# A change to a kernel

A Trainium2 kernel in Tile. Each change is traced through the code before it is run; then its result is given, and at the end why.

## The inputs

From the reference program:

~~~python
kernel_name = 'mk_hybrid_d2_jaxref_r8_ca6d5e'
~~~

The reference program's inputs, by name, type and shape:

~~~text
L0_attn_a_X: float32 [16, 256, 128]
L0_attn_a_W_q: float32 [128, 256]
L0_attn_a_W_k: float32 [128, 256]
L0_attn_a_W_v: float32 [128, 256]
L0_attn_a_W_o: float32 [256, 128]
L0_attn_a_lambda_q1: float32 [8, 16]
L0_attn_a_lambda_k1: float32 [8, 16]
L0_attn_a_lambda_q2: float32 [8, 16]
L0_attn_a_lambda_k2: float32 [8, 16]
L0_attn_a_rms_scale: float32 [32]
L0_attn_b_Wq: float32 [128, 128]
L0_attn_b_Wk: float32 [128, 128]
L0_attn_b_Wv: float32 [128, 128]
L0_attn_b_Wo: float32 [128, 128]
L0_ffn_gate_w: float32 [128, 8]
L0_ffn_gate_b: float32 [8]
L0_ffn_sh_w1: float32 [128, 512]
L0_ffn_sh_b1: float32 [512]
L0_ffn_sh_w2: float32 [512, 128]
L0_ffn_sh_b2: float32 [128]
L0_ffn_ew1: float32 [8, 128, 512]
L0_ffn_eb1: float32 [8, 512]
L0_ffn_ew2: float32 [8, 512, 128]
L0_ffn_eb2: float32 [8, 128]
L1_attn_a_Wq: float32 [128, 128]
L1_attn_a_bq: float32 [128]
L1_attn_a_Wk: float32 [128, 128]
L1_attn_a_bk: float32 [128]
L1_attn_a_Wv: float32 [128, 128]
L1_attn_a_bv: float32 [128]
L1_attn_b_gamma1: float32 [128]
L1_attn_b_W_in: float32 [384, 128]
L1_attn_b_conv_w: float32 [192, 1, 4]
L1_attn_b_conv_b: float32 [192]
L1_attn_b_W_gates: float32 [384, 192]
L1_attn_b_b_gates: float32 [384]
L1_attn_b_forget_base: float32 [192]
L1_attn_b_W_out: float32 [128, 192]
L1_attn_b_gamma2: float32 [128]
L1_attn_b_W_grow: float32 [512, 128]
L1_attn_b_W_shrink: float32 [128, 256]
L1_ffn_norm1_w: float32 [128]
L1_ffn_norm2_w: float32 [128]
L1_ffn_wq: float32 [128, 128]
L1_ffn_wk: float32 [128, 128]
L1_ffn_wv: float32 [128, 128]
L1_ffn_wo: float32 [128, 128]
L1_ffn_router_w: float32 [128, 8]
L1_ffn_sh_gate: float32 [128, 256]
L1_ffn_sh_up: float32 [128, 256]
L1_ffn_sh_down: float32 [256, 128]
L1_ffn_e_gate: float32 [8, 128, 256]
L1_ffn_e_up: float32 [8, 128, 256]
L1_ffn_e_down: float32 [8, 256, 128]
~~~

## The kernel

This version passes the check below. Parts that the changes do not touch are left out, as marked.

~~~python
import heapq
import math
from contextlib import ExitStack
import concourse.bass as bass
import concourse.tile as tile
from concourse import mybir
from concourse.masks import make_identity
from concourse._compat import with_exitstack
F32 = mybir.dt.float32
F16 = mybir.dt.float16
I32 = mybir.dt.int32
AF = mybir.ActivationFunctionType
ALU = mybir.AluOpType
AX = mybir.AxisListType
PSUM = bass.MemoryType.PSUM
DRAM = bass.MemoryType.DRAM
P = 128
SHARE = dict(wgt="wqkv_d", wqkv_f="wqkv_b", wo_f="wo_b", gus1="w1s0", ds1="w2s0", win="wqkv_s")
NPAIR = 8
GROUPS = ((0, 1, 2), (3, 4, 5), (6, 7))
E = 8
NT = [4 * len(g) for g in GROUPS]
MT = [2 * n + E - 1 for n in NT]
NTX, MTX = max(NT), max(MT)
WS = 64.0
IWS = 1.0 / WS
NEG = -60000.0
HC = 96
class Clock:
    SETS = {AF.Gelu: 1, AF.Sqrt: 2, AF.Ln: 3}
    def __init__(self, nc):
        self.nc = nc
        self.n = 0
        self.free = {}
        self.tiles = {}
        self.rings = {}
        self.hw = 0.0
        self.set = 0
        self.last = 0.0
    def tile(self, t, tag, bufs):
        r = self.rings.setdefault(tag, [])
        r.append(t.name)
        w = 0.0
        if len(r) > bufs:
            o = self.tiles.get(r.pop(0))
            if o:
                w = max(o)
        self.tiles[t.name] = [w, 0.0]
        return t
    def ready(self, t):
        return self.tiles.get(t.name, (0.0, 0.0))[0]
    @staticmethod
    def size(ap):
        n = 1
        for st, k in ap.ap[1:]:
            n *= k
        return n
    def feed(self):
        ins = self.nc.cur_bb.bb.instructions
# ... lines 60 to 65 stand in the diff
        wr = [a for a in x.outs if hasattr(a, "bass_ap")]
        if not wr:
            return
        out = wr[0]
        t = 0.0
        for a in rd:
            q = self.tiles.get(a.bass_ap.tensor.name)
            if q:
                t = max(t, q[0])
        for a in wr:
            q = self.tiles.get(a.bass_ap.tensor.name)
            if q:
                t = max(t, q[1] if op == "Matmult" else max(q))
        n = self.size(out)
        s = max(t + 60.0, self.free.get(e, 0.0))
        if op == "Matmult":
            d = max(n, 64) * (4 if rd[0].dtype == F32 else 1) / 2.4
            if out.ap[0][1] <= 32:
                d *= 0.3
            end, self.free[e] = s + d + 60, s + d
            self.dur = d
        elif "DMA" in op or "Dma" in op:
            if e == mybir.EngineType.Pool:
                self.free[e] = s + 1040
                end = s + 3000
            else:
                s = max(t, self.hw)
                self.hw = s + (625 if "Transpose" in op else 450)
                end = self.hw + 1500 + n * out.ap[0][1] * (2 if out.dtype == F16 else 4) / 250.0
        else:
            if e == mybir.EngineType.Activation:
                d = 60 + 0.84 * n + 100 * (len(rd) - 1)
                f = self.SETS.get(getattr(x, "func", None), 0)
                if f != self.set:
                    d += 1280
                    self.set = f
            elif e == mybir.EngineType.Pool:
                d = 150 + 2.1 * n if op == "TensorTensor" else 60 + 1.04 * n
            else:
                m = max([self.size(a) for a in rd] + [n])
                d = 65 + 1.04 * m * (0.3 if out.dtype == F16 and all(a.dtype == F16 for a in rd[:1]) and len(rd) < 3 else 1)
            end = self.free[e] = s + d
            self.dur = d
        self.last = end
        for a in rd:
            q = self.tiles.setdefault(a.bass_ap.tensor.name, [0.0, 0.0])
            q[1] = max(q[1], end)
        for a in wr:
            q = self.tiles.setdefault(a.bass_ap.tensor.name, [0.0, 0.0])
            q[0] = max(q[0], end)
class Pool:
    def __init__(self, pool, clock, n):
        self.pool, self.clock, self.n = pool, clock, n
    def tile(self, shape, dt, name=None, tag=None, **kw):
        k = dict(kw)
        if tag is not None:
            k["tag"] = tag
        t = self.pool.tile(shape, dt, name=name, **k)
        return self.clock.tile(t, (id(self), tag or name), kw.get("bufs", self.n))
class Seg:
    def __init__(self, **kw):
        self.__dict__.update(kw)
class Model:
    def __init__(self, ctx, tc, I, out, blocks=range(8), trace=None):
        self.trace = trace
        self.tc = tc
        self.nc = tc.nc
        self.I = I
        self.out = out
        nc = self.nc
        ep = ctx.enter_context
        self.clock = ck = Clock(nc)
        self.cp = Pool(ep(tc.tile_pool(name="cp", bufs=1)), ck, 1)
        self.ap_ = Pool(ep(tc.tile_pool(name="ap", bufs=2)), ck, 2)
        self.sm = Pool(ep(tc.tile_pool(name="sm", bufs=3)), ck, 3)
        self.dp = Pool(ep(tc.tile_pool(name="dp", bufs=1, space=DRAM)), ck, 1)
        self.ps = Pool(ep(tc.tile_pool(name="ps", bufs=1, space=PSUM)), ck, 1)
        self.blocks = list(blocks)
        self.mm = self.nc.tensor.matmul
        self.consts()
        self.x = []
        for p in range(NPAIR):
            t = self.cp.tile([P, 4, P], F32, name=f"x{p}")
            nc.sync.dma_start(t, I["L0_attn_a_X"][2 * p:2 * p + 2].rearrange("b (t p) d -> p (b t) d", p=P))
            self.x.append(t)
# ... lines 151 to 154 left out
        return self.ps.tile(shape, F32, tag="S", bufs=2, name=n)
    def psT(self, shape, n="ST"):
        return self.ps.tile(shape, F32, tag="ST", bufs=2, name=n)
    def psV(self, shape, n="pv"):
        return self.ps.tile(shape, F32, tag="pv", bufs=1, name=n)
    def psM(self, shape, n="misc", dt=F32):
        return self.ps.tile(shape, dt, tag="misc", bufs=1, name=n)
    def psF(self, shape, n="ff"):
        return self.ps.tile(shape, F32, tag="ff", bufs=2, name=n)
    def take(self, ring):
        t = ring.pop(0)
        ring.append(t)
        assert id(t) not in self.taken
# ... lines 168 to 181 left out
    def consts(self):
        nc, cp = self.nc, self.cp
# ... lines 184 to 205 left out
        for i in range(4):
# ... lines 207 to 211 left out
            self.vp.append(t)
        self.qk = []
        for i in range(6):
# ... lines 215 to 217 left out
            self.qk.append(t)
# ... lines 219 to 228 left out
        pi = self.oT([P, 1], "p32", I32)
        nc.gpsimd.iota(pi, pattern=[[0, 1]], base=0, channel_multiplier=1)
        nc.vector.tensor_scalar(out=pi, in0=pi, scalar1=31, scalar2=None, op0=ALU.bitwise_and)
# ... lines 232 to 236 left out
        for i in range(2):
            nc.vector.tensor_scalar(out=self.mhl[:, i:i + 1], in0=pi, scalar1=i, scalar2=None, op0=ALU.is_equal)
# ... lines 239 to 263 left out
    def load_w(self, name, parts, rowscale=None):
        nc = self.nc
        N = sum(n for _, n in parts)
# ... lines 267 to 272 left out
        if rowscale is not None:
            nc.vector.tensor_scalar(out=t[:rows, :N], in0=t[:rows, :N], scalar1=rowscale, scalar2=None, op0=ALU.mult)
        w = self.cp.tile([rows, 2, N], F16, name=name, tag=SHARE.get(name, name))
        self.split(w[:, 0], w[:, 1], t[:rows, :N])
        return w
    def load_wT(self, name, srcs, kdim=P, ksplit=1, colscale=None):
        nc = self.nc
        N = sum(s.shape[0] for s in srcs)
        w = self.cp.tile([kdim, 2, ksplit, N], F16, name=name, tag=SHARE.get(name, name))
        o = 0
        for s in srcs:
# ... lines 284 to 286 left out
            for k in range(ksplit):
# ... lines 288 to 290 left out
                if colscale is not None:
# ... lines 292 to 306 left out
    def prep(self, what):
        if what in self.prepped:
            return
        self.prepped.add(what)
        getattr(self, "prep_" + what)()
    def prep_L0a(self):
        nc, I = self.nc, self.I
# ... lines 314 to 333 left out
        I = self.I
# ... lines 335 to 338 left out
        I = self.I
# ... lines 340 to 347 left out
    def prep_L0f(self):
        nc, I = self.nc, self.I
# ... lines 350 to 353 left out
        self.w2s0 = self.cp.tile([P, 4, P], F32, name="w2s0")
        nc.sync.dma_start(self.w2s0, I[a + "sh_w2"].rearrange("(c p) d -> p c d", p=P))
        def bias(r, out, n, b1, b2):
# ... lines 357 to 361 left out
            for k, sc in ((0, WS), (1, 2 * WS)):
                self.split(out[:, :, k], r[:, :, k], r[:, :, k], scale=sc)
# ... lines 364 to 369 left out
        be = self.kmt([P, E * P], "be", I32)
# ... lines 371 to 381 left out
        nc, I = self.nc, self.I
# ... lines 383 to 387 left out
        nc, I = self.nc, self.I
# ... lines 389 to 406 left out
    def prep_L1b(self):
        nc, I = self.nc, self.I
# ... lines 409 to 424 left out
        fb = self.cp.tile([HC, 2], F32, name="fb")
        nc.sync.dma_start(fb, I[a + "forget_base"].rearrange("(c p) -> p c", p=HC))
# ... lines 427 to 429 left out
        nc.vector.tensor_scalar(out=ab, in0=fb, scalar1=-1.0, scalar2=None, op0=ALU.mult)
        nc.vector.tensor_tensor(out=mn, in0=ab, in1=fb, op=ALU.min)
        nc.scalar.activation(ab, mn, AF.Exp)
        nc.scalar.activation(ab, ab, AF.Ln, bias=1.0)
        nc.vector.tensor_scalar(out=mn, in0=fb, scalar1=0.0, scalar2=None, op0=ALU.max)
# ... lines 435 to 438 left out
    def rsqrt(self, parts, tag="rq"):
        nc = self.nc
        n = sum(v.shape[1] for v, _, _ in parts)
# ... lines 442 to 452 left out
        for _ in range(3):
# ... lines 454 to 458 left out
    def stats(self, mv, o, src):
        nc = self.nc
        st = self.sm.tile([P, 4, 6], F32, tag="bst", bufs=2, name="bst")
        for t in range(4):
            nc.vector.bn_stats(out=st[:, t, :], in_=src[:, t, :])
        for t in range(4):
            nc.vector.bn_aggr(out=mv[:, o + t, :], in_=st[:, t, :])
    def center(self, out, src, nb, sc):
        for t in range(4):
            if nb is None:
                self.nc.scalar.activation(out[:, t, :], src[:, t, :], AF.Copy, scale=sc[:, t:t + 1])
            else:
                self.nc.scalar.activation(out[:, t, :], src[:, t, :], AF.Identity, scale=sc[:, t:t + 1], bias=nb[:, t:t + 1])
    def nbias(self, mean, sc, n, tag):
        nb = self.sm.tile([P, n], F32, tag=tag, bufs=3, name=tag)
        o = nb.rearrange("p (a n) -> p a n", a=sc.shape[1]) if len(sc.shape) == 3 else nb
        self.nc.vector.scalar_tensor_tensor(out=o, in0=mean, scalar=-1.0, in1=sc, op0=ALU.mult, op1=ALU.mult)
# ... lines 476 to 492 left out
    def seg_stats(self, sg, h):
        nc = self.nc
        ch = sg.chunks[h]
        m = 4 * len(ch)
        mv = self.sm.tile([P, m, 2], F32, tag="bmv", bufs=3, name="bmv")
        for k, i in enumerate(ch):
            self.stats(mv, 4 * k, self.x[sg.pairs[i]])
            yield
        var = mv[:, :, 1]
        parts = [(var, 1.0, 1e-5)]
        if sg.norm == "rms":
            parts.append((var, 1.0 + 1e-6, 1e-11))
        elif sg.norm == "hawk":
            parts.append((var, 1.0, 0.0))
        n = len(parts)
        r = self.rsqrt(parts, "sq").rearrange("p (a n) -> p a n", n=m)
        nb = self.nbias(mv[:, None, :, 0].to_broadcast([P, n, m]), r, m * n, f"nb{m * n}").rearrange("p (a n) -> p a n", n=m)
        for k, i in enumerate(ch):
            sl = slice(4 * k, 4 * k + 4)
            sg.st[i] = (r[:, :, sl], nb[:, :, sl])
        yield
    def seg_apply(self, sg, i):
        p = sg.pairs[i]
        x = self.x[p]
        r, nb = sg.st[i]
        if sg.norm != "ln":
            xn = self.xnt()
            self.center(xn, x, nb[:, 0], r[:, 0])
            sg.xn[p] = xn
            yield
        k = r.shape[1] - 1
        h = self.oT([P, 4, P], "h32")
        self.center(h, x, nb[:, k], r[:, k])
        _, sg.xT[p] = self.hl_T(h, False)
        yield
    def mm3(self, out, l, r, first=True, last=True):
        self.mm(out, lhsT=l[0], rhs=r[0], start=first, stop=False)
        self.mm(out, lhsT=l[0], rhs=r[1], start=False, stop=False)
        self.mm(out, lhsT=l[1], rhs=r[0], start=False, stop=last)
    def attn_front(self, sg, u):
# ... lines 533 to 538 left out
        for t in range(2):
            tt = 2 * (u.b % 2) + t
            QK = self.take(self.qk)
            ps = self.psM([P, 256], "qkp")
            self.mm3(ps, (xT[:, tt, 0, :], xT[:, tt, 1, :]), (w[:, 0, o:o + 256], w[:, 1, o:o + 256]))
# ... lines 544 to 551 left out
            QKs.append(QK)
# ... lines 553 to 556 left out
    def attn_v(self, sg, u):
# ... lines 558 to 565 left out
        ps = self.psM([P, 2, P], "vps")
        for t in range(2):
            tt = 2 * (u.b % 2) + t
            self.mm3(ps[:, t, :], (xT[:, tt, 0, :], xT[:, tt, 1, :]), (w[:, 0, o:o + P], w[:, 1, o:o + P]))
# ... lines 570 to 733 left out
    def attn_out(self, sg, u):
# ... lines 735 to 739 left out
        ps = self.psM([P, 2, P], "oproj")
        n = len(wo)
        for t in range(2):
            for c in range(n):
                self.mm3(ps[:, t, :], (ots[c][:, t, 0, :], ots[c][:, t, 1, :]), (wo[c][:, 0, :], wo[c][:, 1, :]),
                         first=(c == 0), last=(c == n - 1))
# ... lines 746 to 763 left out
        ps = self.psM([P, 4, P], "sv")
# ... lines 765 to 788 left out
    def single_core(self, sg, u):
        nc = self.nc
        q, k, V, mT = u.qk[:, 0], u.qk[:, 1], u.V, u.mT
        for bb in range(2):
            T = self.psT([P, 2, 256])
            o = bb * 256
            for kb in range(2):
                self.mm3(T[:, kb, :], (k[:, 0, o + kb * P:o + kb * P + P], k[:, 1, o + kb * P:o + kb * P + P]),
                         (q[:, 0, o:o + 256], q[:, 1, o:o + 256]), last=False)
# ... lines 798 to 810 left out
    def route(self, g, pr, L1):
        nc = self.nc
        NT_, MT_ = NT[g], MT[g]
# ... lines 814 to 853 left out
        A = T3("A", F16)
# ... lines 855 to 900 left out
        pi = self.psF([P, MT_], "inv")
        n = 8 if NT_ % 8 == 0 else 6
        for k in range(0, K, n):
            oa = self.oT([P, n, MT_], "oa")
            v.tensor_tensor(out=oa, in0=self.itile[:, None, :MT_].to_broadcast([P, n, MT_]),
                            in1=af[:, 0, k:k + n, None].to_broadcast([P, n, MT_]), op=ALU.is_equal)
            oat = self.ap_.tile([P, n, MT_], F16, tag="oat", bufs=2, name="oat")
            v.tensor_tensor(out=oat, in0=oa, in1=itok[:, k // NT_, k % NT_:k % NT_ + n, None].to_broadcast([P, n, MT_]), op=ALU.mult)
            ob = self.oT([P, n, P], "ob", F16)
            v.tensor_tensor(out=ob, in0=self.i1r[:, None, :].to_broadcast([P, n, P]),
                            in1=af[:, 1, k:k + n, None].to_broadcast([P, n, P]), op=ALU.is_equal)
            for i in range(n):
                self.mm(pi, lhsT=ob[:, i, :], rhs=oat[:, i, :], start=(k + i == 0), stop=(k + i == K - 1))
            yield
        inv = self.sm.tile([P, MT_], I32, tag="r_inv", bufs=2, name="r_inv")
        v.tensor_copy(inv, pi)
        self._rt = dict(wt=wt, pos=pos, wi=wi, inv=inv)
        yield
    def stage_tiles(self, g, ts, rt, tab, tw):
        nc = self.nc
        xg = self.ap_.tile([P, 2, 256], F16, tag="xg", bufs=2, name="xg")
        ws = []
        for i, t in enumerate(ts):
            w = self.wst("wt")
            ws.append(w)
            nc.gpsimd.indirect_dma_start(out=xg[:, i], out_offset=None, in_=self.xh[g][:],
                                         in_offset=bass.IndirectOffsetOnAxis(ap=rt["inv"][:, t:t + 1], axis=0))
            r = nc.sync.value_load(rt["wi"][0:1, t:t + 1], min_val=0, max_val=(E - 1) * P)
            nc.sync.dma_start(w[:, :tw], tab[bass.ds(r, P), :])
        n = len(ts)
        xt = self.ap_.tile([P, 2, 2, P], F16, tag="xtm", bufs=2, name="xtm")
        nc.sync.dma_start_transpose(out=xt[:, :n].rearrange("p i a c -> p (i a) c"), in_=xg[:, :n].rearrange("p i c -> p (i c)"))
        return Seg(ts=ts, w=ws, xt=xt)
    def hidden(self, tl, L1):
        tl.h, pss = [], []
        for i in range(len(tl.ts)):
            ws = tl.w[i].bitcast(F16)
            ps = self.psF([P, 4, P], "h")
            for c in range(4):
                self.mm3(ps[:, c, :], (ws[:, c * P:(c + 1) * P], ws[:, 512 + c * P:512 + (c + 1) * P]), (tl.xt[:, i, 0], tl.xt[:, i, 1]), last=L1)
                if not L1:
                    self.mm(ps[:, c, :], lhsT=ws[:, 2048:2048 + P], rhs=self.sel[:, c, :], start=False, stop=True)
            pss.append(ps)
        for ps in pss:
            h = self.oF([P, 2 if L1 else 4, P], "hf")
            tl.h.append(h)
            if L1:
                self.swiglu(h, ps[:, 0:2, :], ps[:, 2:4, :], self.ap_.tile([P, 2, P], F32, tag="th", bufs=2, name="th"))
            else:
                self.gelu(h, ps)
    def gelu(self, h, g):
        nc = self.nc
        c = 0.044715
        nc.scalar.activation(h, g, AF.Square, scale=IWS)
        nc.vector.scalar_tensor_tensor(out=h, in0=h, scalar=1.0 / c, in1=g, op0=ALU.add, op1=ALU.mult)
        nc.scalar.activation(h, h, AF.Tanh, scale=c * math.sqrt(2.0 / math.pi) * IWS)
        nc.vector.scalar_tensor_tensor(out=h, in0=h, scalar=1.0, in1=g, op0=ALU.add, op1=ALU.mult)
    def swiglu(self, h, g, u, th):
        nc = self.nc
        nc.scalar.activation(th, g, AF.Tanh, scale=0.5 * IWS)
        nc.vector.scalar_tensor_tensor(out=th, in0=th, scalar=1.0, in1=g, op0=ALU.add, op1=ALU.mult)
        nc.vector.scalar_tensor_tensor(out=h, in0=u, scalar=0.5 * IWS * IWS, in1=th, op0=ALU.mult, op1=ALU.mult)
    def down(self, g, tl, L1):
        nc = self.nc
        n, nt = (2 if L1 else 4), len(tl.ts)
        wf = [w.bitcast(F32) for w in tl.w]
        py = self.psF([P, 2, P], "y")
        for i in range(nt):
            for c in range(n):
                self.mm(py[:, i], lhsT=tl.h[i][:, c, :], rhs=wf[i][:, 512 + c * P:512 + (c + 1) * P], start=(c == 0), stop=(L1 and c == n - 1))
            if not L1:
                self.mm(py[:, i], lhsT=self.sel[:, 0, :], rhs=tl.w[i].bitcast(F16)[:, 2048 + P:2048 + 2 * P], start=False, stop=True)
        y = self.ap_.tile([P, 2, P], F32, tag="ysb", bufs=2, name="ysb")
        nc.scalar.activation(y[:, :nt], py[:, :nt], AF.Copy, scale=1.0 if L1 else 0.5 * IWS)
        t = tl.ts[0]
        nc.sync.dma_start(self.ybuf[g][t * P:(t + nt) * P].rearrange("(i p) c -> p i c", p=P), y[:, :nt])
    def moe(self, g, rt, L1):
        tab, tw = (self.tab1, self.tw1) if L1 else (self.tab0, self.tw0)
        q = []
        groups = [list(range(k, min(k + 2, MT[g]))) for k in range(0, MT[g], 2)]
# ... lines 981 to 993 stand in the diff
            hl = self.ap_.tile([P, 4, 256], F32, tag="shl", bufs=1, name="shl")
            r = (xT[:, 2 * h:2 * h + 2, 0, :], xT[:, 2 * h:2 * h + 2, 1, :])
            for c2 in range(2):
                ps = (self.psT if c2 else self.psS)([P, 2, 256], "sh")
                for i in range(2):
                    c = 2 * c2 + i
                    self.mm3(ps[:, i], (self.w1s0[:, 0, c * P:(c + 1) * P], self.w1s0[:, 1, c * P:(c + 1) * P]), r, last=False)
                    self.mm(ps[:, i], lhsT=self.bs0[:, 0, :], rhs=self.sel[:, c, None, :].to_broadcast([P, 2, P]), start=False, stop=True)
                self.gelu(hl[:, 2 * c2:2 * c2 + 2], ps)
                yield
            py = self.psM([P, 2, P], "shy")
            for t in range(2):
                for c in range(4):
                    self.mm(py[:, t, :], lhsT=hl[:, c, t * P:(t + 1) * P], rhs=self.w2s0[:, c, :], start=(c == 0), stop=False)
                self.mm(py[:, t, :], lhsT=self.sel[:, 0, :], rhs=self.bs0[:, 1, :], start=False, stop=True)
                yield
            xs = self.x[p][:, 2 * h:2 * h + 2, :]
            nc.vector.scalar_tensor_tensor(out=xs, in0=py, scalar=0.5 * IWS, in1=xs, op0=ALU.mult, op1=ALU.add)
    def shared1(self, p, xT):
        nc = self.nc
        w = self.gus1
        for h in range(2):
            r = (xT[:, 2 * h:2 * h + 2, 0, :], xT[:, 2 * h:2 * h + 2, 1, :])
            pg = self.psT([P, 2, 256], "shg")
            pu = self.psS([P, 2, 256], "shu")
            for c in range(2):
                self.mm3(pg[:, c], (w[:, 0, c * P:(c + 1) * P], w[:, 1, c * P:(c + 1) * P]), r)
            for c in range(2):
                self.mm3(pu[:, c], (w[:, 0, 256 + c * P:256 + (c + 1) * P], w[:, 1, 256 + c * P:256 + (c + 1) * P]), r)
            hl = self.ap_.tile([P, 2, 256], F32, tag="shl", bufs=1, name="shl")
            self.swiglu(hl, pg, pu, self.oT([P, 2, 256], "th"))
            yield
            py = self.psM([P, 2, P], "shy")
            for t in range(2):
                for c in range(2):
                    self.mm(py[:, t, :], lhsT=hl[:, c, t * P:(t + 1) * P], rhs=self.ds1[:, c, :], start=(c == 0), stop=(c == 1))
            xs = self.x[p][:, 2 * h:2 * h + 2, :]
            nc.vector.tensor_tensor(out=xs, in0=py, in1=xs, op=ALU.add)
            yield
    def ffn_front(self, sg, i):
        nc = self.nc
        L1, p = sg.L1, sg.pairs[i]
        self.prep("L1m" if L1 else "L0f")
        src = sg.att.xn[p] if L1 else self.x[p]
        mv = self.sm.tile([P, 4, 2], F32, tag="bmvF", bufs=2, name="bmvF")
        self.stats(mv, 0, src)
        if L1:
            e = self.sm.tile([P, 4], F32, tag="rmeF", bufs=1, name="rmeF")
            nc.vector.tensor_tensor(out=e, in0=mv[:, :, 0], in1=mv[:, :, 0], op=ALU.mult)
            nc.vector.tensor_tensor(out=e, in0=e, in1=mv[:, :, 1], op=ALU.add)
            sc, nb = self.rsqrt([(e, 1.0, 1e-6)]), None
        else:
            sc = self.rsqrt([(mv[:, :, 1], 1.0, 1e-5)])
            nb = self.nbias(mv[:, :, 0], sc, 4, "nbF")
        yield
        h = self.oT([P, 4, P], "h32F")
        self.center(h, src, nb, sc)
        hl, xT = self.hl_T(h, True)
        self.padd(self.x[p], self.x[p], src if L1 else h)
        nc.sync.dma_start(self.xh[sg.g][4 * i * P:4 * (i + 1) * P].rearrange("(t p) c -> p t c", p=P), hl.rearrange("p t a c -> p t (a c)"))
        yield
        if i == 0:
            sg.pr = self.sm.tile([P, NT[sg.g], E], F32, tag="r_pr", bufs=3, name="r_pr")
        gw = self.gw1 if L1 else self.gw0
        ps = self.psM([P, 4, E], "lg")
        for t in range(4):
            self.mm3(ps[:, t, :], (xT[:, t, 0, :], xT[:, t, 1, :]), (gw[:, 0, :], gw[:, 1, :]))
        pr = sg.pr[:, 4 * i:4 * i + 4, :]
        if L1:
            nc.vector.tensor_scalar(out=pr, in0=ps, scalar1=IWS, scalar2=None, op0=ALU.mult)
        else:
            nc.vector.scalar_tensor_tensor(out=pr, in0=ps, scalar=IWS, in1=self.gb0[:, None, :].to_broadcast([P, 4, E]),
                                           op0=ALU.mult, op1=ALU.add)
        yield
        yield from (self.shared1 if L1 else self.shared0)(p, xT)
    def ffn(self, sg):
        nc = self.nc
        L1, g = sg.L1, sg.g
        for f in sg.fronts:
            yield from f
        yield from self.route(g, sg.pr, L1)
        rt = self._rt
        yb = self.ybuf[g]
        yield from self.moe(g, rt, L1)
        for i, p in enumerate(sg.pairs):
            for c in range(2):
                yg = self.ap_.tile([P, 4, P], F32, tag="yg", bufs=2, name="yg")
                for k in range(4):
                    t = 4 * i + k
                    nc.gpsimd.indirect_dma_start(out=yg[:, k], out_offset=None, in_=yb[:],
                                                 in_offset=bass.IndirectOffsetOnAxis(ap=rt["pos"][:, c, t:t + 1], axis=0))
                    nc.scalar.activation(yg[:, k], yg[:, k], AF.Copy, scale=rt["wt"][:, t, c:c + 1])
                self.padd(self.x[p], self.x[p], yg)
            if sg.last:
                nc.sync.dma_start(self.out[2 * p:2 * p + 2].rearrange("b (t p) d -> p (b t) d", p=P), self.x[p])
            sg.done = i + 1
            yield
    def hawk_a(self, sg, u):
# ... lines 1092 to 1095 left out
        A = self.ptt([P, 4, 2, 256], "kA")
        gg, vp, v = A[:HC, 0], A[:HC, 1], A[:HC, 2]
        vh = A[:HC, 3].rearrange("p c n -> p (c n)").bitcast(F16).rearrange("p (h c n) -> p h c n", h=2, c=2)
        ps = self.psM([HC, 2, 256], "kg")
        for c in range(2):
            self.mm3(ps[:, c], (self.win[:, 0, c * HC:(c + 1) * HC], self.win[:, 1, c * HC:(c + 1) * HC]), r)
        nc.scalar.activation(gg, ps, AF.Gelu, scale=IWS)
        yield
        ps = self.psM([HC, 2, 256], "kv")
        t0, t1 = self.oT([HC, 2, 256], "kt0"), A[:HC, 3]
# ... lines 1106 to 1108 left out
        for c in range(2):
            nc.scalar.activation(v[:, c], ps[:, c], AF.Identity, scale=self.cw[:, c, 3:4], bias=self.cb[:, c:c + 1])
            for k, t in ((2, vp), (1, t1), (0, t0)):
                nc.scalar.activation(t[:, c], ps[:, c], AF.Copy, scale=self.cw[:, c, k:k + 1])
        yield
        for k, t in ((2, vp), (1, t1), (0, t0)):
# ... lines 1115 to 1120 left out
    def hawk_b(self, sg, u):
        nc = self.nc
        gg, v, vh, be = u.gg, u.v, u.vh, u.vp
        C = self.kmt([P, 2, 2, 256], "kC")
        al, xg = C[:HC, 0], C[:HC, 1]
        for half in range(2):
            ps = self.psM([HC, 2, 256], "kgt")
            for i in range(2):
                c = 2 * half + i
                for k in range(2):
                    self.mm3(ps[:, i], (self.wgt[:, 0, k, c * HC:(c + 1) * HC], self.wgt[:, 1, k, c * HC:(c + 1) * HC]),
                             (vh[:, 0, k], vh[:, 1, k]), first=(k == 0), last=(k == 1))
# ... lines 1133 to 1142 left out
        nc.scalar.activation(be, be, AF.Sqrt, scale=-1.0, bias=self.c1e[:HC])
# ... lines 1144 to 1153 left out
        py = self.psM([P, 2, P], "ko")
        for t in range(2):
            for k in range(2):
                self.mm3(py[:, t, :], (hw[:, 0, k, t * P:(t + 1) * P], hw[:, 1, k, t * P:(t + 1) * P]),
                         (self.wout[:, 0, k, :], self.wout[:, 1, k, :]), first=(k == 0), last=(k == 1))
# ... lines 1159 to 1162 left out
    def hawk_c(self, sg, u):
# ... lines 1164 to 1171 left out
        nc.vector.tensor_tensor(out=e, in0=e, in1=mv[:, :, 1], op=ALU.add)
        sc = self.rsqrt([(e, 1.0, 0.0)])
        h = self.oT([P, 4, P], "h32k")
        self.center(h, xn, None, sc)
        _, xT = self.hl_T(h, False)
        self.padd(self.x[u.p], self.x[u.p], xn)
        yield
        for hf in range(2):
            r = (xT[:, 2 * hf:2 * hf + 2, 0, :], xT[:, 2 * hf:2 * hf + 2, 1, :])
            hlk = self.ap_.tile([P, 2, 2, 256], F16, tag="QT2", bufs=2, name="hlk")
            pg = self.psS([P, 2, 256], "kg2")
            pu = self.psT([P, 2, 256], "kv2")
            for c in range(2):
                self.mm3(pg[:, c], (self.wgr[:, 0, c * P:(c + 1) * P], self.wgr[:, 1, c * P:(c + 1) * P]), r)
            s32 = self.oT([P, 2, 256], "ks")
            nc.scalar.activation(s32, pg, AF.Gelu, scale=IWS)
            for c in range(2):
                o = 256 + c * P
                self.mm3(pu[:, c], (self.wgr[:, 0, o:o + P], self.wgr[:, 1, o:o + P]), r)
            nc.vector.scalar_tensor_tensor(out=s32, in0=pu, scalar=IWS, in1=s32, op0=ALU.mult, op1=ALU.mult)
            nc.vector.tensor_copy(hlk[:, 0], s32)
            self.psub(hlk[:, 1], s32, hlk[:, 0])
            yield
            py = self.psM([P, 2, P], "ky")
            for t in range(2):
                for k in range(2):
                    self.mm3(py[:, t, :], (hlk[:, 0, k, t * P:(t + 1) * P], hlk[:, 1, k, t * P:(t + 1) * P]),
                             (self.wsh[:, 0, k, :], self.wsh[:, 1, k, :]), first=(k == 0), last=(k == 1))
            xs = self.x[u.p][:, 2 * hf:2 * hf + 2, :]
            nc.vector.scalar_tensor_tensor(out=xs, in0=py, scalar=IWS, in1=xs, op0=ALU.mult, op1=ALU.add)
            yield
    def t_segment(self, i, g):
        pairs = list(GROUPS[g])
        sg = Seg(i=i, g=g, pairs=pairs, xT={}, xn={}, st={}, norm="ln", keep=False, diff=False, HPG=4, NG=2, causal=True,
                 scale=1.0 / math.sqrt(8.0), F=None)
        if i == 0:
            sg.kind, sg.diff, sg.HPG, sg.NG, sg.scale = "attn", True, 2, 4, 0.25
        elif i == 2:
            sg.kind = "attn"
        elif i == 4:
            sg.kind = "single"
        elif i in (5, 7):
            sg.kind, sg.norm, sg.keep, sg.causal = "attn", "rms", True, False
        else:
            sg.kind, sg.norm = "hawk", "hawk"
        n = len(pairs)
        sg.chunks = [list(range(k, min(k + 2, n))) for k in range(0, n, 2)]
        sg.units = []
        for k, p in enumerate(pairs):
            if sg.kind == "single":
                sg.units.append(Seg(p=p, pi=k, first=True))
                continue
            for b in (2 * p, 2 * p + 1):
                if sg.kind == "hawk":
                    sg.units.append(Seg(p=p, b=b, pi=k, first=b % 2 == 0))
                    continue
                us = [Seg(p=p, b=b, hf=hf, pi=k, first=(b % 2 == 0 and hf == 0)) for hf in range(2)]
                us[0].twin, us[1].twin = us[1], us[0]
                sg.units += us
        return sg
    STAGES = dict(
        diff=[("attn_front", -2.9, 0.9, 2), ("attn_km", -1.75, 0.3, 2), ("attn_v", -1.2, 0.1, 1), ("attn_max", -1.45, 1.0, 6),
              ("attn_core", 0.0, 1.0, 10), ("attn_fin", 1.05, 0.7, 4), ("attn_out", 2.3, 0.1, 1)],
        causal=[("attn_front", -3.2, 1.4, 2), ("attn_km", -1.75, 0.3, 2), ("attn_v", -1.2, 0.1, 1), ("attn_max", -1.45, 1.0, 6),
                ("attn_core", 0.0, 1.0, 10), ("attn_fin", 1.05, 0.4, 2), ("attn_out", 2.1, 0.1, 1)],
        full=[("attn_front", -3.2, 1.4, 2), ("attn_km", -1.75, 0.3, 2), ("attn_v", -1.2, 0.1, 1), ("attn_max", -1.45, 1.0, 8),
              ("attn_core", 0.0, 1.0, 12), ("attn_fin", 1.05, 0.4, 2), ("attn_out", 2.1, 0.1, 1)],
        single=[("single_front", -2.0, 0.9, 3), ("single_max", -1.0, 0.6, 3), ("single_core", 0.0, 1.0, 4)],
        hawk=[("hawk_a", -1.4, 1.0, 5), ("hawk_b", 0.0, 1.2, 5), ("hawk_c", 1.6, 1.2, 5)],
    )
    UNIT = dict(diff=7.5, causal=5.5, full=7.0, single=5.0, hawk=7.0)
    def main(self):
        nc = self.nc
        mm, trn = nc.tensor.matmul, nc.tensor.transpose
        self.cost = 0.0
        def matmul(out, lhsT, rhs, **kw):
            n = 1
            for d in rhs.shape[1:]:
                n *= d
            self.cost += max(n, 64) * (4 if rhs.dtype == F32 else 1) * (0.3 if lhsT.shape[1] == 32 else 1) / 2400.0
# ... lines 1252 to 1279 stand in the diff
        t = 4 * 7.5
        plan, prev = [], {}
        for blk, g in order:
            sg = self.t_segment(blk, g)
            nm = {"attn": "diff" if sg.diff else ("causal" if sg.causal else "full")}.get(sg.kind, sg.kind)
            U = sg.U = self.UNIT[nm]
            sg.nm = nm
            sg.lead = -min(s[1] for s in self.STAGES[nm])
            sg.lag = max(s[1] + s[2] for s in self.STAGES[nm])
            sg.upp = len(sg.units) // len(sg.pairs)
            if g in prev:
                for ch in sg.chunks:
                    t = max(t, prev[g].pair_end(ch[-1]) + (sg.lead + 1.65) * U - ch[0] * sg.upp * U)
            sg.t0 = t
            t += U * len(sg.units)
            sg.t1 = t
            sg.pair_end = lambda i, sg=sg: sg.t0 + ((i + 1) * sg.upp - 1 + sg.lag) * sg.U
            sg.F = ffn_after.get(blk)
            if sg.F not in self.blocks:
                sg.F = None
            plan.append(sg)
            prev[g] = sg
        fsegs = [sg for sg in plan if sg.F is not None]
        t = 0.0
        for k, sg in enumerate(fsegs):
            ready = sg.pair_end(len(sg.pairs) - 1) + 0.02 + 0.6 * sg.U * sg.upp
            tot = (self.FCOST1 if sg.F > 4 else self.FCOST0) * len(sg.pairs) / 4
            sg.f0 = max(ready, t)
            stop = sg.f0 + tot
            nxt = [s2 for s2 in plan[plan.index(sg) + 1:] if s2.g == sg.g]
            if nxt:
                stop = nxt[0].t0 - (nxt[0].lead + 1.7) * nxt[0].U
            sg.f1 = max(min(stop, sg.f0 + self.FMAX * tot), sg.f0 + 1.0)
# ... lines 1313 to 1331 stand in the diff
                if sg.i == 0:
                    sg.w, sg.wo = self.wqkv_d, self.wo_d
                elif sg.i == 2:
# ... lines 1335 to 1384 stand in the diff
                nc.sync.dma_start(self.out[2 * p:2 * p + 2].rearrange("b (t p) d -> p (b t) d", p=P), self.x[p])
    FCOST0, FCOST1, FMAX = 100.0, 80.0, 1.3
    ORDER = [(0, 0), (0, 1), (0, 2), (2, 0), (2, 1), (2, 2), (4, 0), (4, 1), (5, 0), (4, 2), (5, 1), (5, 2),
             (6, 0), (6, 1), (7, 0), (6, 2), (7, 1), (7, 2)]
_INS = ['L0_attn_a_X', 'L0_attn_a_W_q', 'L0_attn_a_W_k', 'L0_attn_a_W_v', 'L0_attn_a_W_o', 'L0_attn_a_lambda_q1',
        'L0_attn_a_lambda_k1', 'L0_attn_a_lambda_q2', 'L0_attn_a_lambda_k2', 'L0_attn_a_rms_scale',
        'L0_attn_b_Wq', 'L0_attn_b_Wk', 'L0_attn_b_Wv', 'L0_attn_b_Wo',
        'L0_ffn_gate_w', 'L0_ffn_gate_b', 'L0_ffn_sh_w1', 'L0_ffn_sh_b1', 'L0_ffn_sh_w2', 'L0_ffn_sh_b2',
        'L0_ffn_ew1', 'L0_ffn_eb1', 'L0_ffn_ew2', 'L0_ffn_eb2',
        'L1_attn_a_Wq', 'L1_attn_a_bq', 'L1_attn_a_Wk', 'L1_attn_a_bk', 'L1_attn_a_Wv', 'L1_attn_a_bv',
        'L1_attn_b_gamma1', 'L1_attn_b_W_in', 'L1_attn_b_conv_w', 'L1_attn_b_conv_b', 'L1_attn_b_W_gates',
        'L1_attn_b_b_gates', 'L1_attn_b_forget_base', 'L1_attn_b_W_out', 'L1_attn_b_gamma2', 'L1_attn_b_W_grow',
        'L1_attn_b_W_shrink',
        'L1_ffn_norm1_w', 'L1_ffn_norm2_w', 'L1_ffn_wq', 'L1_ffn_wk', 'L1_ffn_wv', 'L1_ffn_wo', 'L1_ffn_router_w',
        'L1_ffn_sh_gate', 'L1_ffn_sh_up', 'L1_ffn_sh_down', 'L1_ffn_e_gate', 'L1_ffn_e_up', 'L1_ffn_e_down']
_OUTS = [((16, 256, 128), 'float32')]
@with_exitstack
def tile_hybrid_model(ctx: ExitStack, tc: tile.TileContext, *args):
    Model(ctx, tc, dict(zip(_INS, args[:-1])), args[-1])
def kernel(**inputs):
    import numpy as _np
    import concourse.bacc as _bacc
    import concourse.tile as _tile
    from concourse import mybir as _mybir
    from concourse.bass_utils import run_bass_kernel_spmd as _run_spmd
    nc = _bacc.Bacc("TRN2", target_bir_lowering=False, num_devices=1)
    arrays, args = {}, []
    for name in _INS:
        a = _np.ascontiguousarray(inputs[name])
        arrays[f"in_{name}_dram"] = a
        args.append(nc.dram_tensor(f"in_{name}_dram", a.shape, _mybir.dt.from_np(a.dtype), kind="ExternalInput").ap())
    for i, (shape, dtype) in enumerate(_OUTS):
        dt = _mybir.dt.from_np(_np.dtype(dtype))
        args.append(nc.dram_tensor(f"out_{i}_dram", shape, dt, kind="ExternalOutput").ap())
    with _tile.TileContext(nc) as tc:
        tile_hybrid_model(tc, *args)
    r = _run_spmd(nc, [arrays], core_ids=[0])
    got = tuple(r.results[0][f"out_{i}_dram"] for i in range(len(_OUTS)))
    return got[0]
~~~

## The check

Each version is built for the chip and then run in the instruction-level simulator with its race detector on. The run must end, and the outputs must be finite and agree with the reference within bounds. A version can fail by a data race, a semaphore race, a deadlock, NaN or inf, wrong values, a read of memory that it has not written, or a refusal by the build. The simulator fills memory that was never written with NaN and refuses most reads of bytes that still belong to an earlier tile. Tile gives a tile its slot at its first write; tiles of one tag take their slots in the order in which the code first writes them, while other ready work may be reordered; a deadlock over slots is found when the kernel is built. The race detector takes semaphore waits and drains, with what follows from them, as order. Queue order serves between TensorE's matmuls and transposes, except in the row-tile case below; on another engine it does not order a compute instruction's write after an earlier compute instruction's read, whatever the distance. It also counts as data races, when nothing orders them, two engines on one PSUM bank and 32-partition quadrant, reads included; two matmuls from different row tiles of one tiling mode into one bank and quadrant; and two Pool instructions in which different Q7 cores both read or both write the same 16 partitions, the cores being counted from each operand's start partition. A wait on an engine's compute instruction covers its earlier compute instructions. Most reads of SBUF or PSUM bytes last written under another tensor's name are refused, padding included.

## Change 1, to the kernel above

~~~diff
--- before.py
+++ after.py
@@ -60,6 +60,9 @@
         for i in range(self.n, len(ins)):
             self.one(ins[i])
         self.n = len(ins)
+        return self.last
+    def pe(self):
+        return self.free.get(mybir.EngineType.PE, 0.0)
     def one(self, x):
         e, op = x.engine, x.opcode
         rd = [a for a in x.ins if hasattr(a, "bass_ap")]
@@ -981,13 +984,13 @@
         for k in range(len(groups) + 2):
             if k < len(groups):
                 q.append(self.stage_tiles(g, groups[k], rt, tab, tw))
-                yield
+                yield [] if k == 0 else [q[-2].xt]
             if 1 <= k <= len(groups):
                 self.hidden(q[-1 if k == len(groups) else -2], L1)
-                yield
+                yield q[0].h if k >= 2 else []
             if k >= 2:
                 self.down(g, q.pop(0), L1)
-                yield
+                yield [q[0].xt] if k == len(groups) else q[0].h if q and k > len(groups) else []
     def shared0(self, p, xT):
         nc = self.nc
         for h in range(2):
@@ -1252,28 +1255,34 @@
             return mm(out, lhsT=lhsT, rhs=rhs, **kw)
         self.mm = matmul
         self.trp = trn
-        heap = []
-        seq = [0]
-        def push(t, fn):
+        ck = self.clock
+        heap, seq = [], [0]
+        def push(t, fn, k=-1):
             seq[0] += 1
-            heapq.heappush(heap, (t, seq[0], fn))
-        fgen = {}
-        def run_gen(t, gen, dt, label=None):
+            heapq.heappush(heap, (t, seq[0], k, fn))
+        def run_gen(t, gen, dt, label=None, k=-1, done=None):
             def step(t):
                 try:
                     next(gen)
                 except StopIteration:
+                    if done:
+                        done(t)
                     return
-                push(t + dt, step)
+                step.ready = ck.feed()
+                push(t + dt, step, k)
             step.label = label
-            push(t, step)
-        def finish_f(key, pairs):
-            f = fgen.get(key)
-            while f and not f["done"] and f["fs"].done < pairs:
-                try:
-                    next(f["gen"])
-                except StopIteration:
-                    f["done"] = True
+            step.ready = 0.0
+            push(t, step, k)
+        fgen = {}
+        waiting = []
+        def front(t):
+            f, dt, lb, k, job = waiting[0]
+            def done(t):
+                job.fronts += 1
+                waiting.pop(0)
+                if waiting:
+                    front(t)
+            run_gen(t, f, dt, lb, k, done)
         order = [(i, g) for i, g in self.ORDER if i in self.blocks]
         ffn_after = {0: 1, 2: 3, 5: 5, 7: 7}
         ffn_before = {2: 1, 4: 3, 6: 5}
@@ -1313,19 +1322,21 @@
             sg.ftot = tot
             t = sg.f1
         if 1 in self.blocks or 3 in self.blocks:
-            push(plan[0].t0, lambda tt: self.prep("L0f"))
+            push(plan[0].t0, lambda tt: self.prep("L0f"), 0)
         if 5 in self.blocks or 7 in self.blocks:
             m = [s for s in plan if s.g == len(GROUPS) - 1 and s.i == 4]
+            k = plan.index(m[0]) if m else 0
             m = m[0].t0 - 3.5 * self.UNIT["single"] if m else plan[0].t0
-            push(m, lambda tt: self.prep("L1m"))
+            push(m, lambda tt: self.prep("L1m"), k)
         for k, sg in enumerate(plan):
             U, lead = sg.U, sg.lead
+            sg.k = k
             for h, ch in enumerate(sg.chunks):
                 def start_norm(tt, sg=sg, h=h, ch=ch):
-                    finish_f((sg.g, ffn_before.get(sg.i)), ch[-1] + 1)
-                    run_gen(tt, self.seg_stats(sg, h), 0.15 * U, (sg.i, sg.g, 'norm', h))
+                    run_gen(tt, self.seg_stats(sg, h), 0.15 * U, (sg.i, sg.g, 'norm', h), sg.k)
                 tn = sg.t0 + ch[0] * sg.upp * U - (lead + 1.6) * U
-                push(tn, start_norm)
+                start_norm.needs = (sg.g, ffn_before.get(sg.i)), ch[-1] + 1
+                push(tn, start_norm, k)
             tn = sg.t0 - (lead + 1.6) * U
             def go_prep(tt, sg=sg):
                 self.prep(self.PREP[sg.i])
@@ -1335,50 +1346,68 @@
                     sg.w, sg.wo = self.wqkv_b, [self.wo_b]
                 elif sg.i in (5, 7):
                     sg.w, sg.wo = self.wqkv_f, [self.wo_f]
-            push(min(plan[k - 1].t0, tn - 5.0) if k else -100.0, go_prep)
+            push(min(plan[k - 1].t0, tn - 5.0) if k else -100.0, go_prep, k)
             for n, u in enumerate(sg.units):
                 tb = sg.t0 + n * U
                 if u.first:
                     def ap(tt, sg=sg, u=u):
-                        run_gen(tt, self.seg_apply(sg, u.pi), 0.1 * U, (sg.i, sg.g, 'apply', u.pi))
-                    push(tb - (lead + 0.6) * U, ap)
+                        run_gen(tt, self.seg_apply(sg, u.pi), 0.1 * U, (sg.i, sg.g, 'apply', u.pi), sg.k)
+                    push(tb - (lead + 0.6) * U, ap, k)
                 for (st, off, span, ny) in self.STAGES[sg.nm]:
                     if st == "attn_front" and not sg.diff and u.hf:
                         continue
                     if st == "attn_v" and not sg.diff and u.hf:
                         continue
                     def go(tt, st=st, sg=sg, u=u, dt=span * U / ny):
-                        run_gen(tt, getattr(self, st)(sg, u), dt, (sg.i, sg.g, st, sg.units.index(u)))
-                    push(tb + off * U, go)
+                        run_gen(tt, getattr(self, st)(sg, u), dt, (sg.i, sg.g, st, sg.units.index(u)), sg.k)
+                    push(tb + off * U, go, k)
             fb = sg.F
             if fb is None:
                 continue
             fs = Seg(g=sg.g, pairs=sg.pairs, L1=sg.i in (5, 7), att=sg, last=(fb == 7), hls=[], done=0)
             fs.fronts = [self.ffn_front(fs, i) for i in range(len(sg.pairs))]
+            job = Seg(gen=self.ffn(fs), done=False, fs=fs, fronts=0, ready=0.0, label=(fb, sg.g, "ffn", 0))
+            fgen[(sg.g, fb)] = job
             for i, f in enumerate(fs.fronts):
-                def ff(tt, f=f, dt=0.12 * U * sg.upp, lb=(fb, sg.g, 'ffront', i)):
-                    run_gen(tt, f, dt, lb)
-                push(sg.pair_end(i) + 0.01, ff)
-            fd = dict(gen=self.ffn(fs), done=False, fs=fs)
-            fgen[(sg.g, fb)] = fd
-            def fgo(tt, fd=fd, sc=(sg.f1 - sg.f0) / sg.ftot):
-                def step(tt):
-                    if fd["done"]:
-                        return
-                    self.cost = 0.0
-                    try:
-                        next(fd["gen"])
-                    except StopIteration:
-                        fd["done"] = True
-                        return
-                    push(tt + (self.cost + 0.25) * sc, step)
-                step.label = (fd["fs"].att.F, fd["fs"].g, "ffn", 0)
-                step(tt)
-            push(sg.f0, fgo)
-        while heap:
-            tt, _, fn = heapq.heappop(heap)
+                def ff(tt, f=(f, 0.12 * U * sg.upp, (fb, sg.g, 'ffront', i), k, job)):
+                    waiting.append(f)
+                    if len(waiting) == 1:
+                        front(tt)
+                push(sg.pair_end(i) + 0.01, ff, k)
+        jobs = [fgen[(sg.g, sg.F)] for sg in fsegs]
+        held, stop, needs = [], None, None
+        while heap or jobs or held:
+            if stop is not None and needs[0].fs.done >= needs[1]:
+                for x in held:
+                    heapq.heappush(heap, x)
+                held, stop = [], None
+            while heap:
+                x = heap[0]
+                nd = getattr(x[3], "needs", None)
+                if stop is None and nd and nd[0] in fgen and fgen[nd[0]].fs.done < nd[1]:
+                    stop, needs = x[2], (fgen[nd[0]], nd[1])
+                if stop is None or x[2] < stop:
+                    break
+                held.append(heapq.heappop(heap))
+            ck.feed()
+            job = jobs[0] if jobs and jobs[0].fronts == len(jobs[0].fs.pairs) else None
+            now = ck.pe()
+            if job is not None and (not heap or max(now, job.ready) <= max(now, getattr(heap[0][3], "ready", 0.0))):
+                if self.trace is not None:
+                    self.trace(now / 1000, job)
+                try:
+                    w = next(job.gen)
+                except StopIteration:
+                    job.done = True
+                    jobs.pop(0)
+                    continue
+                t = ck.feed()
+                job.ready = t if w is None else max([0.0] + [ck.ready(x) for x in w])
+                continue
+            assert heap
+            tt, _, _, fn = heapq.heappop(heap)
             if self.trace is not None:
-                self.trace(tt, fn)
+                self.trace(now / 1000, fn)
             fn(tt)
         if 7 not in self.blocks:
             for p in range(NPAIR):
~~~

### Trace

1. Hunks in order.
- `feed` now returns `self.last`, and `pe()` reads the modelled PE time. No chip memory is touched.
- `moe`: three `yield`s now carry lists of tiles (`q[-2].xt`, `q[0].h`, `q[0].xt`).
- `main`: heap entries gain a plan index `k`. `finish_f` is removed. `run_gen` gets `done`, and `front`/`waiting` make the ffn fronts serial.
- Preps and `start_norm` get `k`, and `start_norm` gets `needs` in place of the forced finish.
- The event loop is rewritten. FFN jobs run one at a time in `fsegs` order, chosen by modelled time, and entries with `k >= stop` are held.
- No shape, tag, bank or operand changes. Only the order in which instructions are written changes.

2. `moe` indices. MT is 31, 31, 23, so `groups` has 16, 16 or 12 entries. At k=0, q has 1 entry and yields `[]`. At k=1, q has 2 entries, `q[-2]` is group 0, and `hidden(q[-2])` sets its `h`. At k=2, q has 3 entries, `q[0].h` exists from k=1, and down pops to 2. A middle trip repeats 3 then 2. At k=len, q holds the last two groups, `hidden(q[-1])` does the last one, `q[0].h` exists, and down leaves one entry, so `[q[0].xt]` is legal. At k=len+1, down empties q and the conditional gives `[]`. No index runs out.

3. Are the yielded objects fit for `ready`? It reads `t.name`. `xt` is a Pool tile, and `Pool.tile` already uses `t.name` on such tiles. `h` comes from `oF`, whose body is left out, so whether it returns a tile or a view is not visible. It stays a small open risk.

4. Model code. `feed` walks `self.nc.cur_bb.bb.instructions`. In `one`, an instruction with no outputs that carry `bass_ap` returns early (`value_load` to a register). A memset has `rd` empty: `[...] + [n]` keeps `max` legal, and `all` over nothing is true. For a matmul, `rd[0]` exists. `pe()` returns a default 0.0. The modelled times only steer a choice between two emissions, so a bad estimate alone changes no data.

5. Question: can a norm read `x` before the FFN below it has been written? `finish_f` did this by force. Now `start_norm.needs = (sg.g, ffn_before.get(sg.i)), ch[-1] + 1`, and when the heap top has `fs.done < nd[1]`, `stop` becomes its k and it goes to `held`. Release needs `needs[0].fs.done >= needs[1]`. `sg.done = i + 1` follows that pair's `padd`. For (2,0), chunk [0,1] needs 2 and chunk [2] needs 3. This holds for a single waiting norm.

6. While `stop` is set, another unmet need is not examined: an entry with `x[2] < stop` runs. Can a norm of lower k come later in time than one of higher k? For (2,0), chunk 1 is at t0+44-26.4 = t0+17.6, and (2,1) chunk 0 is at or after t0+66-26.4 = t0+39.6. For (4,0), chunk 1 is at t0+10-18 = t0-8, and (4,1) chunk 0 is at t0-3 or later. For (6,0), chunk 1 is at t0+28-21 = t0+7, and (6,1) chunk 0 is at t0+21. Norms of blocks 5 and 7 have no need, since `get` gives None and the key is absent from `fgen`. Norms with needs therefore arrive in k order, and none slips under.

7. Can the loop stick at `assert heap`? The held norm waits for a job whose segment has lower k. Earlier jobs in `fsegs` have lower k still, so their fronts carry k below `stop` and are not held. `waiting` is first in, first out, and `pair_end` grows along the plan among F segments, so a held front never stands before a lower one. When the heap empties, `jobs[0].fronts` equals its pair count and the job runs. When jobs finish, `held` is returned at the loop's top.

8. Shared tags with one slot. `gus1` uses tag `w1s0` and `ds1` uses `w2s0`. If L1m were written before the last `shared0`, its first writes of `gus1` and `ds1` would wait for slots whose old weights still have readers to come. The L1m prep is at t0(4,2)-17.5 with the k of (4,2); that segment's norm is at t0-18 and needs F3 of group 2 done, so L1m stays held until then. `ffn_front` of (5,0) can also call `prep("L1m")`, and (5,0) has k=8 below 9. Its front, however, is behind the F3 fronts in `waiting`, and every F3 `shared0` is inside those. The order holds.

9. The other shares are `wqkv_f` over `wqkv_b`, and `win` over `wqkv_s`. Holding only moves lower k ahead of higher k. The readers of `wqkv_b` are k 3 to 5 and its overwriter is k 8. The readers of `wqkv_s` go to k 9 and the hawk prep is k 12. The overwriters do not move ahead.

10. Serial fronts. `shl` has one buffer and `shared0` holds it across yields; through `waiting`, at most one front is now open. An L0 front takes about 11 steps of 0.12·30 = 3.6, which is 40 against a pair spacing of 30, so fronts lag. L0 fronts read `self.x[p]`, which nothing else updates before the job ends. L1 fronts read `sg.att.xn`: 7 steps of 3.36 are about 24 against 28, so there is no growing backlog there. The ring depth of `xnt` is left out.

11. `r_pr` has 3 buffers and is held from a segment's first front to its `route`. (2,0) cannot start until F1 of group 0 is far enough, so at most one `pr` per group lives, three in all.

12. `psM` "shy" in `shared0` is held across a yield with `misc` at one buffer. A later `misc` tile waits for its release, which depends on matmuls reading `hl`, `w2s0` and `sel`, and on the add to `x`. None of these needs a later `misc` tile. Tile reorders ready work, so no cycle forms. Each `start=True` group in that bank finishes before the next one opens, as before. `pi` in the `ff` ring is held across route yields, but jobs no longer overlap, which is safer than before.

13. Held segments with live tiles. (5,1)'s norm is at t0-33.6, before (4,2)'s at about t0-28, while its apply is at t0-26.6. Its `nb16` and `sq` tiles can wait while (5,0) continues. (5,0)'s fronts use `rq` and `nbF`. (4,2) adds `nb8`, and (6,2) beside (7,1) makes two `nb16` tiles of three. When (4,1) chunk 1 is held, (4,0) has only max and core stages left, with no new front. The manual rings `qk` and `vp` keep their take order. `taken` is mostly left out.

14. Semaphores and PSUM exclusion are all produced by Tile from the tracked accesses; none is hand-written. `self._rt` is read right after `route`, with no yield between its last yield resuming and the read, and with one job at a time.

15. Weighing. No certain fault is visible. The riskiest access is L1m's first write of `gus1` over `w1s0`, closed by the front queue and the k hold. The remaining risk is a slot cycle in a ring not printed (D), or `.name` on what `oF` returns (H). The forecast is a pass.

Verdict before the run: it passes the check (chance of passing: 73 in 100).

### Result

The version passed the check.

## Why change 1 passed

A near version deadlocked:

~~~text
DeadlockException: Deadlock detected!
Tile ds1_24157 (needed by I-24158, InstDMACopy from kernel.py::397) is waiting for a slot of tag 'w2s0' of pool 'cp' (bufs=1); all of that tag's slots are held by w2s0_491.
Tile shl_12426 (needed by I-12436, InstActivation from kernel.py::957) is waiting for a slot of tag 'shl' (without tag= or offset=, a tile's tag is its name) of pool 'ap' (bufs=1); all of that tag's slots are held by shl_12391.
Tile S_12821 (needed by I-12822, InstMatmult from kernel.py::1255) is waiting for a slot of tag 'S' (without tag= or offset=, a tile's tag is its name) of pool 'ps' (bufs=2); all of that tag's slots are held by sh_12427, sh_12797.
[cut]
~~~

From that version to this one:

~~~diff
--- before.py
+++ after.py
@@ -1267,5 +1267,5 @@
                 except StopIteration:
                     if done:
-                        done()
+                        done(t)
                     return
                 step.ready = ck.feed()
@@ -1275,4 +1275,13 @@
             push(t, step, k)
         fgen = {}
+        waiting = []
+        def front(t):
+            f, dt, lb, k, job = waiting[0]
+            def done(t):
+                job.fronts += 1
+                waiting.pop(0)
+                if waiting:
+                    front(t)
+            run_gen(t, f, dt, lb, k, done)
         order = [(i, g) for i, g in self.ORDER if i in self.blocks]
         ffn_after = {0: 1, 2: 3, 5: 5, 7: 7}
@@ -1360,9 +1369,9 @@
             job = Seg(gen=self.ffn(fs), done=False, fs=fs, fronts=0, ready=0.0, label=(fb, sg.g, "ffn", 0))
             fgen[(sg.g, fb)] = job
-            def front_done(job=job):
-                job.fronts += 1
             for i, f in enumerate(fs.fronts):
-                def ff(tt, f=f, dt=0.12 * U * sg.upp, lb=(fb, sg.g, 'ffront', i), k=k, front_done=front_done):
-                    run_gen(tt, f, dt, lb, k, front_done)
+                def ff(tt, f=(f, 0.12 * U * sg.upp, (fb, sg.g, 'ffront', i), k, job)):
+                    waiting.append(f)
+                    if len(waiting) == 1:
+                        front(tt)
                 push(sg.pair_end(i) + 0.01, ff, k)
         jobs = [fgen[(sg.g, sg.F)] for sg in fsegs]
~~~

The easiest place to break is tag `shl` of pool `ap`, with `bufs=1`. `shared0` writes `hl` for `c2` 0 and 1 with a `yield` after each, then reads it in the down matmuls across more yields. A second front that writes its `shl` inside that span waits for a release that depends on instructions written after it.

Here `if len(waiting) == 1: front(tt)` starts a front only when no other is open, and `done(t)` starts the next only at `StopIteration`. One `shl` is therefore filled, read and released before the next front's first write.

The near version called `run_gen(tt, f, dt, lb, k, front_done)` for each front as its heap entry came up, whether or not another front was still open. For F1 an L0 front lasts about 11 · 3.6 = 39.6 against a pair spacing of 30, so fronts overlap. Its message matches: `shl_12426`, needed by the activation I-12436, waits while `shl_12391` holds the slot. `sh_12427`, likely that same front's first `sh` tile from `psS`, keeps an `S` slot because its gelu cannot write, and `S_12821` then waits behind it. `ds1_24157` waits for `w2s0_491`, likely because `shared0` readers never finish. The rest of the cycle is cut.

The slot count comes from the code and the message; the rule that tiles of one tag are first written in written order is the one stated under The check.

On a chip. No chip run of this version is shown, and a pass in the simulator leaves that open.

The trace in hindsight. The forecast was right. Step 10 decided it: `shl` has one buffer, `shared0` holds it across yields, and fronts are now serial. Its figures recount: 3 + 8 = 11 yields, 39.6 against 30; L1 gives 7 · 3.36 = 23.52 against 28. Two steps contain slips that do not change the forecast. Step 9 calls `wqkv_f` and `win` the other shares, but `SHARE` also puts `wgt` over `wqkv_d` and `wo_f` over `wo_b`; the readers of `wqkv_d` are k 0 to 2 and hawk starts at k 12, and `wo_f` follows `wqkv_f`. Step 13 says that the fronts of (5,0) use `nbF`, but `ffn_front` sets `nb` to `None` when `L1` is true, so only L0 fronts use that tag.

Step 7 supplies what serial fronts also need, that a held front never stands before a needed one. Step 8 closes `w1s0` and `w2s0`; the near message shows `w2s0` stuck.

The result settles step 3's doubt about `.name` on what `oF` returns, and step 15's doubt about a slot cycle in a ring not printed, for this build. Steps 3, 10 and 13 rested partly on left-out lines (`oF`, `xnt`, `taken`).

To carry over. When a change reorders interleaved generators, list each tag whose tile stays live across a `yield`, and check that no more of its tiles can be live at once than that tag has buffers, or that what their holders still have to do needs no later tile of that tag.
